# Chunked gated recurrence, then routed expert attention with residual output

A Trainium2 kernel in raw Bass, and a series of changes to it. Each change is traced through the code, then its result is given.

The recurrence stage walks 32 sequences of 512 tokens in chunks of 128, four to a sequence, in one software-pipelined loop over `steps` that every engine runs in its own queue. The sync queue loads x and ctx into the `xr` and `cin` rings and stores x1; Pool weights keys and centres values; TensorE does transposes, scores, decay logarithms, products and state updates in PSUM banks; ScalarE takes the exponentials and copies banks out; VectorE does gate steps, masking products and norms. The gate rows of sequence n go into `rows[n % 2]` as bf16 parts, and `log_inter` and `log_decay` turn them into exponents in `l_ps`. Only semaphores order the engines, with wait values computed by `log_at`, `inner`, `outer` and the `Rings` numbering. Later stages route tokens to experts, attend, project and scatter the result.

## The inputs

The reference program's inputs, by name, type and shape:

~~~text
x: float32 [32, 512, 512]
ctx_1024: float32 [32, 512, 512]
L0_xattn_igate_w: float32 [8, 1536]
L0_xattn_igate_b: float32 [8]
L0_xattn_fgate_w: float32 [8, 1536]
L0_xattn_fgate_b: float32 [8]
L0_xattn_out_w: float32 [512]
L0_ffn_attn_mask: bool [2048, 2048]
L0_ffn_Wg: float32 [512, 16]
L0_ffn_Wq: float32 [16, 512, 64]
L0_ffn_bq: float32 [16, 64]
L0_ffn_Wkv: float32 [16, 512, 128]
L0_ffn_bkv: float32 [16, 128]
L0_ffn_Wo: float32 [16, 64, 512]
L0_ffn_bo: float32 [512]
L0_ffn_ln_g: float32 [512]
L0_ffn_ln_b: float32 [512]
~~~

## The kernel

This version passes the check below. Parts that the changes do not touch are left out, as marked.

~~~python
from contextlib import ExitStack
import concourse.bass as bass
from concourse import mybir
ALU = mybir.AluOpType
ACT = mybir.ActivationFunctionType
AX = mybir.AxisListType
F32 = mybir.dt.float32
BF16 = mybir.dt.bfloat16
P = 128
MASKED = -1.0e30
LOWEST = -3.0e38
LN_EPS = 1e-5
DEN_EPS = 1e-6
class Rings:
    def __init__(self, steps, chunks):
        self.steps, self.chunks = steps, chunks
        self.transposed, self.small = {}, {}
        for g in steps:
            for kind, G in (("ctx", g + 8), ("hat", g + 8), ("x1", g - 3)):
                if 0 <= G < chunks:
                    self.transposed[kind, G] = len(self.transposed) + 1
            for slot in range(3):
# ... lines 23 to 25 left out
    def gate_key(self, g, slot):
        kind = (("gates", "columns", "logits"), ("cumsum", "g_rows", None), ("m_columns", None, None),
                ("rows", "router", None))[g % 4][slot]
        n = {"router": g // 4 - 1, "logits": g // 4 - 2}.get(kind, g // 4 + 1)
        return (kind, n) if kind and 0 <= n < self.chunks // 4 else None
def inner(G):
    return G - G // 4
def outer(G):
    return G + 1 - (G + 1) // 4
def log_at(G, kind):
    base = 3 * G - (G + 3) // 4
    if G % 4:
        return base + 1 + ("inter", 0, 1).index(kind)
    return base + 1 + kind
def after(eng, sem, value):
    if value > 0:
        eng.wait_ge(sem, value)
def recurrence_stage(nc, scope, nb, args, x1_dram, keep):
    x, ctx, consts, gate_w, gate_b, out_w, wg = args
    logits_all, rstd_all, moments = keep
    S, E = x.shape[1:]
    NC, KC, NH = S // P, E // P, 8
    DH = E // NH
    V = DH + 1
    NE = logits_all.shape[2]
    NG = 2 * NH
    GC = NG + NH
    CHUNKS = nb * NC
    AHEAD, BEHIND = 13, 5
    XR, CR, TR, HR, VR, NR = 20, 14, 9, 3, 3, 4
    steps = range(-AHEAD, CHUNKS + BEHIND)
    order = Rings(steps, CHUNKS)
    def sb(name, shape, dt=F32):
        return scope.enter_context(nc.sbuf_tensor("rec_" + name, shape, dt))
    def psum(name):
        return scope.enter_context(nc.psum_tensor("rec_" + name, [P, 4 * P], F32))
    def sem(name):
        return scope.enter_context(nc.semaphore("rec_" + name))
    xr = sb("x_ring", [P, XR, E])
    cin = sb("ctx_ring", [P, CR, E])
    xh = sb("x_hat", [P, HR, E])
    qt = sb("q_t", [P, TR, KC, P])
    kt = sb("k_t", [P, TR, KC, P])
    v1 = sb("v_one", [P, VR, NH, V])
    kw = sb("k_weighted", [P, 2, NH, DH])
    dmat = [sb(f"d{e}", [P, KC, P]) for e in range(2)]
    cmat = [sb(f"c{e}", [P, KC, P]) for e in range(2)]
    em = [sb(f"em{i}", [P, KC, P]) for i in range(2)]
    qe = [sb(f"q_inter{i}", [P, KC, P]) for i in range(2)]
    num = sb("num", [P, NR, NH, V])
    sq = sb("squares", [P, NH, DH])
    hn = [sb(f"hn{i}", [P, NH, DH]) for i in range(2)]
# ... lines 78 to 103 left out
    lnf = sb("ln_f", [P, NC, NH])
    negf = sb("neg_f", [P, NC, NH])
    logf = sb("log_f", [P, NC, NH])
    cums = sb("cums", [P, NC, NH])
    gm = sb("gm", [P, 2, NC, NH])
    rest1 = sb("rest1", [P, 2, NC, NH])
    mrow = sb("m_rows", [NH, S])
    floor = sb("floor", [NH, S])
    exarg = sb("ex_arg", [P, 2, NC, NH])
    ex = [sb(f"ex{p}", [P, 2, NC, NH]) for p in range(2)]
    rin = sb("rows_in", [P, NC, 2, 4, NH], BF16)
    rows = [sb(f"rows{p}", [P, S], BF16) for p in range(2)]
    xstat = sb("x_stat", [P, 2, 6])
    xagg = sb("x_agg", [P, 4, 2])
    xve = sb("x_ve", [P, 2])
    xrn = sb("x_rn", [P, 4, 2])
    ystat = sb("y_stat", [P, 2, 6])
    yve = sb("y_ve", [P, NC])
    dab = sb("den_abs", [P, 2, NH])
    den = sb("den", [P, 2, NH])
    dsq = sb("den_sq", [P, 2, NH])
    ssum = sb("ssum", [P, 2, NH])
    harg = sb("harg", [P, 2, NH])
    hrs = sb("hrs", [P, 2, NH])
    l_ps = psum("l_ps")
    s_ps = [psum(f"s_ps{e}") for e in range(2)]
    o_ps = [psum(f"o_ps{e}") for e in range(2)]
    u_ps = psum("u_ps")
    tp_ps = psum("tp_ps")
    sm_ps = psum("sm_ps")
    x_in = [sem(f"x_in{i}") for i in range(8)]
    c_in = [sem(f"c_in{i}") for i in range(8)]
    x1_st = [sem(f"x1_st{i}") for i in range(4)]
    const_in, setup, link_s, mean_set, means = sem("const_in"), sem("setup"), sem("setup_link"), sem("mean_set"), sem("means")
    pool_set = sem("pool_set")
    x_link, x_var, x_ve, x_pow, x_rs = sem("x_link"), sem("x_var"), sem("x_ve_done"), sem("x_pow"), sem("x_rs")
    x_hat = sem("x_hat_done")
    tp_full, tp_read = sem("tp_full"), sem("tp_read")
    sm_full, sm_read = sem("sm_full"), sem("sm_read")
    abs_done, exp_done, ln_done, logf_done = sem("abs_done"), sem("exp_done"), sem("ln_done"), sem("logf_done")
    negf_done, negm_done = sem("negf_done"), sem("negm_done")
    part0, rest0, part1, rin_done = sem("part0"), sem("rest0"), sem("part1"), sem("rin_done")
    ex_done = sem("ex_done")
    v1_done, kw_done, qe_done, dec_done = sem("v1_done"), sem("kw_done"), sem("qe_done"), sem("dec_done")
    l_full, l_read, s_full, c_done = sem("l_full"), sem("l_read"), sem("s_full"), sem("c_done")
    o_full, o_read, u_full, st_done = sem("o_full"), sem("o_read"), sem("u_full"), sem("st_done")
    dab_done, den_done, dsq_done, sq_done = sem("dab_done"), sem("den_done"), sem("dsq_done"), sem("sq_done")
    ssum_done, harg_done = sem("ssum_done"), sem("harg_done")
    hrs_done, hn_done, hw_done, x1_done = sem("hrs_done"), sem("hn_done"), sem("hw_done"), sem("x1_done")
    y_link, y_var, y_ve, y_rs = sem("y_link"), sem("y_var"), sem("y_ve_done"), sem("y_rs")
    NLOADS = 9
    def valid(G):
        return 0 <= G < CHUNKS
    def dram_tile(t, G):
        return t[G // NC, G % NC * P:(G % NC + 1) * P, :]
    def small(eng, sig, key, step=0):
        after(eng, sig, order.small[key] + step)
    block = scope.enter_context(nc.Block())
    @block.sync
    def _(sp):
        for dst, src in ((ident[:], consts[0]), (triu[:], consts[1]), (ones[:], consts[2]), (gw_in[:], gate_w),
                         (gbias[:], gate_b), (w8[:], out_w), (wr[:], wg),
                         (kt[:].rearrange("p t k s -> p (t k s)")[:, 0:16 * P], consts[4:20].rearrange("n p f -> p n f")),
                         (qt[:].rearrange("p t k s -> p (t k s)")[:, 0:5 * P], consts[20:25].rearrange("n p f -> p n f"))):
            sp.dma_start(dst, src).then_inc(const_in, 16)
        def load_x(G):
            after(sp, x_var, G - 7)
            if G >= XR:
                sp.wait_ge(x1_st[G % 4], 16 * ((G - XR) // 4 + 1))
                sp.wait_ge(y_var, G - XR + 1)
                sp.wait_ge(tp_full, order.transposed["x1", G - XR])
            sp.dma_start(xr[:, G % XR, :], dram_tile(x, G)).then_inc(x_in[G % 8], 16)
        def load_ctx(G):
            old = G - CR
            if G >= 8:
                sp.wait_ge(tp_full, order.transposed["ctx", G - 8])
            after(sp, v1_done, old + 1)
            if old >= 0:
                sp.wait_ge(kw_done, outer(old))
            sp.dma_start(cin[:, G % CR, :], dram_tile(ctx, G)).then_inc(c_in[G % 8], 16)
        def store(G):
            sp.wait_ge(x1_done, G + 1)
            after(sp, x1_st[G % 4], 16 * (G // 4))
            sp.dma_start(dram_tile(x1_dram, G), xr[:, G % XR, :]).then_inc(x1_st[G % 4], 16)
        for g in steps:
            if valid(g + 13):
                load_x(g + 13)
            if valid(g + 12):
                load_ctx(g + 12)
            if valid(g - 3):
                store(g - 3)
        for i in range(4):
            sp.wait_ge(x1_st[i], 16 * (CHUNKS // 4))
    @block.gpsimd
    def _(pool):
        nc.gpsimd.memset(mean_w[:], 1.0 / E).then_inc(mean_set, 1)
        nc.gpsimd.memset(v1[:], 1.0)
        for p in range(2):
            nc.gpsimd.memset(rows[p][:], 0.0)
        nc.gpsimd.memset(rin[:], 0.0)
        nc.gpsimd.memset(deps[:], (DH * LN_EPS) ** 0.5 * DEN_EPS)
        nc.gpsimd.memset(leps[:], LN_EPS)
        nc.gpsimd.memset(floor[:], LOWEST)
        nc.gpsimd.memset(mhalf[:], -0.5).then_inc(pool_set, 1)
        pool.wait_ge(pool_set, 1)
        pool.wait_ge(setup, 1)
        def weigh_keys(G):
            n, c = divmod(G, NC)
            pool.wait_ge(ex_done, n + 1)
            if outer(G) > 2:
                pool.wait_ge(u_full, outer(G) - 2)
            pool.wait_ge(c_in[G % 8], 16 * (G // 8 + 1))
            w = ex[n % 2][:, 0, c, :].unsqueeze(2).broadcast_to([P, NH, DH])
            nc.gpsimd.tensor_tensor(kw[:, outer(G) % 2], cin[:, G % CR, :].rearrange("p (h d) -> p h d", h=NH), w,
                                    ALU.mult).then_inc(kw_done, 1)
        def values(G):
            n, c = divmod(G, NC)
            small(pool, sm_read, ("columns", n))
            if G >= VR:
                pool.wait_ge(o_full, G - VR + 1)
                pool.wait_ge(u_full, outer(G - VR))
            pool.wait_ge(c_in[G % 8], 16 * (G // 8 + 1))
            mean = gates[n % 2][:, c, NG:GC].unsqueeze(2).broadcast_to([P, NH, DH])
            nc.gpsimd.tensor_tensor(v1[:, G % VR, :, 0:DH], cin[:, G % CR, :].rearrange("p (h d) -> p h d", h=NH), mean,
                                    ALU.subtract).then_inc(v1_done, 1)
        def input_scales(G):
            i = G % 4
            pool.wait_ge(x_ve, G // 2 + 1)
            after(pool, x_hat, G - 2)
            nc.gpsimd.tensor_tensor(xrn[:, i:i + 2, 0], xve[:], mhalf[:, 0:2], ALU.pow).then_inc(x_pow, 1)
        def head_scales(G):
            pool.wait_ge(dsq_done, G + 1)
            pool.wait_ge(ssum_done, G + 1)
            nc.gpsimd.tensor_tensor(harg[:, G % 2], dsq[:, G % 2], ssum[:, G % 2], ALU.add).then_inc(harg_done, 1)
            pool.wait_ge(harg_done, G + 1)
            after(pool, hn_done, G - 1)
            nc.gpsimd.tensor_tensor(hrs[:, G % 2], harg[:, G % 2], mhalf[:], ALU.pow).then_inc(hrs_done, 1)
        def log_forget(n):
            pool.wait_ge(ln_done, n + 1)
            pool.wait_ge(negf_done, n + 1)
            if n:
                small(pool, sm_full, ("cumsum", n - 1))
            nc.gpsimd.tensor_tensor(logf[:], negf[:], lnf[:], ALU.add).then_inc(logf_done, 1)
        def first_rest(n):
            pool.wait_ge(part0, n + 1)
            nc.gpsimd.tensor_tensor(rest1[:], gm[:], rin[:, :, :, 0, :].rearrange("p c a h -> p a c h"), ALU.subtract
                                    ).then_inc(rest0, 1)
        def second_rest(n):
            pool.wait_ge(part1, n + 1)
            nc.gpsimd.tensor_tensor(rin[:, :, :, 2, :], rest1[:].rearrange("p a c h -> p c a h"), rin[:, :, :, 1, :],
                                    ALU.subtract).then_inc(rin_done, 1)
        def out_weights(G):
            h = hn[G % 2][:].rearrange("p h d -> p (h d)")
            pool.wait_ge(hn_done, G + 1)
            nc.gpsimd.tensor_tensor(h, h, w8[:], ALU.mult).then_inc(hw_done, 1)
        def token_scales(n):
            pool.wait_ge(y_ve, n + 1)
            nc.gpsimd.tensor_tensor(rstd_all[:, :, n], yve[:], mhalf[:, 0:NC], ALU.pow).then_inc(y_rs, 1)
        for g in steps:
# ... lines 263 to 279 left out
            if 0 <= n < nb and g % 4 == 2:
                first_rest(n)
        pool.wait_ge(y_rs, nb)
    @block.tensor
    def _(pe):
# ... lines 285 to 288 left out
        mm.then_inc(means, 1)
        pe.wait_ge(setup, 1)
        pe.wait_ge(pool_set, 1)
        def turn(src, key):
            after(pe, tp_read, order.transposed[key] - 1)
            for k in range(KC):
                mm = nc.tensor.transpose(tp_ps[:, k * P:(k + 1) * P], src[:, k * P:(k + 1) * P], ident[:])
            mm.then_inc(tp_full, 1)
        def turn_ctx(G):
            pe.wait_ge(c_in[G % 8], 16 * (G // 8 + 1))
            turn(cin[:, G % CR, :], ("ctx", G))
        def turn_hat(G):
            pe.wait_ge(x_hat, G + 1)
            turn(xh[:, G % HR, :], ("hat", G))
        def turn_x1(G):
            pe.wait_ge(x1_done, G + 1)
            turn(xr[:, G % XR, :], ("x1", G))
# ... lines 306 to 348 left out
                mm = nc.tensor.transpose(sm_ps[:, 0:P], lsb[:], ident[:])
            mm.then_inc(sm_full, 1)
        def scores(g):
            t = g % TR
            pe.wait_ge(tp_read, order.transposed["hat", g])
            after(pe, c_done, 2 * g)
            for k in range(KC):
                for e in range(2):
                    r = slice(DH * e, DH * (e + 1))
                    mm = nc.tensor.matmul(s_ps[e][:, k * P:(k + 1) * P], kt[r, t, k, :], qt[r, t, k, :],
                                          start=True, stop=True)
            mm.then_inc(s_full, 1)
        def log_inter(G):
            n, c = divmod(G, NC)
            small(pe, sm_read, ("rows", n))
            after(pe, l_read, log_at(G, "inter") - 1)
            src = rows[n % 2]
            for k in range(KC):
                o = l_ps[:, k * P:(k + 1) * P]
                nc.tensor.matmul(o, sel_q[:, 0, k, :], src[:, c * P:(c + 1) * P], start=(k == 0), stop=False)
                mm = nc.tensor.matmul(o, sel_q[:, 1, k, :], src[:, c * P - 1:c * P].broadcast_to([P, P]),
                                      start=False, stop=(k == KC - 1))
            mm.then_inc(l_full, 1)
        def log_decay(G, e):
            n, c = divmod(G, NC)
            small(pe, sm_read, ("rows", n))
            after(pe, l_read, log_at(G, e) - 1)
            cols = rows[n % 2][:, c * P:(c + 1) * P]
            nc.tensor.matmul(l_ps[:], ident_bf[:], mask_bf[:].rearrange("p k s -> p (k s)"), start=True, stop=False)
            nc.tensor.matmul(l_ps[:], cols, sel_g[:, e].rearrange("p k s -> p (k s)"), start=False, stop=False)
            for k in range(KC):
                mm = nc.tensor.matmul(l_ps[:, k * P:(k + 1) * P], sel_m[:, e, k, :], cols, start=False, stop=(k == KC - 1))
            mm.then_inc(l_full, 1)
        def products(g):
            c = g % NC
            pe.wait_ge(v1_done, g + 1)
            after(pe, o_read, 2 * g)
            if c > 0:
                pe.wait_ge(qe_done, inner(g))
                pe.wait_ge(st_done, outer(g - 1))
                for k in range(KC):
                    for s in range(0, P, DH):
                        for e in range(2):
                            r = slice(DH * e, DH * (e + 1))
                            nc.tensor.matmul(o_ps[e][s:s + DH, k * V:(k + 1) * V], qe[g % 2][r, k, s:s + DH],
                                             state[r, k, :], start=(k == 0), stop=False)
            for e in range(2):
                pe.wait_ge(c_done, 2 * g + e + 1)
                for k in range(KC):
                    for s in range(0, P, DH):
                        mm = nc.tensor.matmul(o_ps[e][s:s + DH, k * V:(k + 1) * V], cmat[e][:, k, s:s + DH],
                                              v1[:, g % VR, 2 * k + e, :], start=(c == 0),
                                              stop=(c == 0 or k == KC - 1))
            mm.then_inc(o_full, 1)
        def updates(g):
            pe.wait_ge(kw_done, outer(g))
            after(pe, st_done, outer(g) - 1)
            for k in range(KC):
                for e in range(2):
                    h = 2 * k + e
                    mm = nc.tensor.matmul(u_ps[DH * e:DH * (e + 1), k * V:(k + 1) * V], kw[:, outer(g) % 2, h, :],
                                          v1[:, g % VR, h, :], start=True, stop=True)
            mm.then_inc(u_full, 1)
        for g in steps:
            last, early = g % 4 == 3, g % 2 == 0
            if valid(g) and g % 4:
                scores(g)
            if valid(g + 8):
                turn_ctx(g + 8)
            if valid(g + 1) and not last:
                log_inter(g + 1)
            if order.gate_key(g, 0) and early:
                gate_group(order.gate_key(g, 0))
            if valid(g):
                products(g)
            if order.gate_key(g, 0) and not early:
                gate_group(order.gate_key(g, 0))
            if valid(g + 8) and last:
                turn_hat(g + 8)
            if valid(g + 1) and last:
                scores(g + 1)
            if valid(g + 1):
# ... lines 431 to 446 left out
    def _(act):
        nc.scalar.preload_act_table_set("natural_log_exp_and_others")
        act.wait_ge(setup, 1)
        act.wait_ge(pool_set, 1)
        def put(dst, kind, G, scale=1.0):
            act.wait_ge(tp_full, order.transposed[kind, G])
            nc.scalar.activation(dst.rearrange("p k s -> p (k s)"), tp_ps[:], ACT.Copy, scale=scale).then_inc(tp_read, 1)
        def put_ctx(G):
            after(act, s_full, G - TR + 1)
            put(kt[:, G % TR], "ctx", G)
        def put_hat(G):
            after(act, s_full, G - TR + 1)
            if G - TR > 0:
                act.wait_ge(qe_done, inner(G - TR))
            put(qt[:, G % TR], "hat", G, DH ** -0.5)
        def put_x1(G):
            after(act, sm_full, order.small["router", G // NC - 1] if G >= NC else 0)
            put(yt[:, G % NC], "x1", G)
        def exponential(G, kind, dst):
            act.wait_ge(l_full, log_at(G, kind))
            nc.scalar.activation(dst[:].rearrange("p k s -> p (k s)"), l_ps[:], ACT.Exp).then_inc(l_read, 1)
        def inter_weights(G):
            if G >= 2:
                after(act, qe_done, inner(G - 2))
                after(act, dec_done, 2 * ((G - 2) // 4) + min((G - 2) % 4, 2))
            exponential(G, "inter", em[G % 2])
        def decay(g):
            after(act, st_done, outer(g - 1))
            act.wait_ge(l_read, log_at(g, "inter"))
            for k in range(KC):
                ins = nc.scalar.activation(decayed[:, k, :], state[:, k, :], ACT.Copy, scale=em[g % 2][:, k, P - 1:P])
            ins.then_inc(dec_done, 1)
        def decay_matrix(G, e):
            after(act, c_done, 2 * (G - 1) + e + 1)
            exponential(G, e, dmat[e])
        def numerators(g):
            act.wait_ge(o_full, g + 1)
            if g >= NR:
                act.wait_ge(hn_done, g - NR + 1)
            for e in range(2):
                nc.scalar.activation(num[:, g % NR].rearrange("p (k e) d -> p e k d", e=2)[:, e],
                                     o_ps[e][:, 0:KC * V].rearrange("p (k d) -> p k d", k=KC), ACT.Copy
                                     ).then_inc(o_read, 1)
        def sum_sizes(G):
            act.wait_ge(o_read, 2 * G + 2)
            after(act, den_done, G - 1)
            nc.scalar.activation(dab[:, G % 2], num[:, G % NR, :, DH], ACT.Abs).then_inc(dab_done, 1)
        def squares(G):
            act.wait_ge(o_read, 2 * G + 2)
            after(act, ssum_done, G)
            nc.scalar.activation(sq[:], num[:, G % NR, :, 0:DH], ACT.Square).then_inc(sq_done, 1)
        def denominators(G):
            act.wait_ge(den_done, G + 1)
            after(act, harg_done, G - 1)
            nc.scalar.activation(dsq[:, G % 2], den[:, G % 2], ACT.Square, bias=deps[:, 0:1], scale=(DH * LN_EPS) ** 0.5
                                 ).then_inc(dsq_done, 1)
        def input_variances(G):
            act.wait_ge(x_var, G + 2)
            after(act, x_pow, G // 2)
            nc.scalar.activation(xve[:], xagg[:, G % 4:G % 4 + 2, 1], ACT.Identity, bias=leps[:, 0:1]).then_inc(x_ve, 1)
        def token_variances(n):
            act.wait_ge(y_var, NC * (n + 1))
            after(act, y_rs, n)
            nc.scalar.activation(yve[:], moments[:, n, :, 1], ACT.Identity, bias=leps[:, 0:1]).then_inc(y_ve, 1)
        def parts(n, i):
            if i == 0:
                act.wait_ge(negm_done, n + 1)
                if n:
                    small(act, sm_full, ("rows", n - 1))
                nc.scalar.activation(rin[:, :, :, 0, :], gm[:].rearrange("p a c h -> p c a h"), ACT.Copy).then_inc(part0, 1)
            else:
                act.wait_ge(rest0, n + 1)
                nc.scalar.activation(rin[:, :, :, 1, :], rest1[:].rearrange("p a c h -> p c a h"), ACT.Copy
                                     ).then_inc(part1, 1)
        def normalise(G):
            act.wait_ge(x_rs, G // 2 + 1)
            if G >= HR:
                act.wait_ge(tp_full, order.transposed["hat", G - HR])
            nc.scalar.activation(xh[:, G % HR, :], xr[:, G % XR, :], ACT.Identity, bias=xrn[:, G % 4, 1:2],
                                 scale=xrn[:, G % 4, 0:1]).then_inc(x_hat, 1)
        def log_sigmoid(n):
# ... lines 528 to 531 left out
            act.wait_ge(abs_done, n + 1)
            nc.scalar.activation(lnf[:], absf[:], ACT.Exp, scale=-1.0).then_inc(exp_done, 1)
            act.wait_ge(exp_done, n + 1)
            nc.scalar.activation(lnf[:], lnf[:], ACT.Ln, bias=1.0).then_inc(ln_done, 1)
        def gate_weights(n):
            small(act, sm_read, ("m_columns", n))
            if n >= 2:
                act.wait_ge(den_done, NC * (n - 1))
                act.wait_ge(kw_done, 3 * (n - 1))
            nc.scalar.activation(ex[n % 2][:], exarg[:], ACT.Exp).then_inc(ex_done, 1)
        for g in steps:
            n = g // 4 + 1
# ... lines 544 to 580 left out
    def _(dve):
        vec = nc.vector
        k = [0]
        def link(ins):
            k[0] += 1
            ins.then_inc(link_s, 1)
            dve.wait_ge(link_s, k[0])
        raw = kt[:].rearrange("p t k s -> p (t k s)")
# ... lines 589 to 595 left out
        vec.tensor_copy(gk[:, :, NG:GC], more[:, 4 * P:4 * P + KC * NH].rearrange("p (k h) -> p k h", k=KC))
        vec.tensor_scalar(gq[:, :, 0:NG], gw_in[:, 0], DH ** 0.5, None, ALU.mult)
        vec.tensor_scalar(w8[:], w8[:], DH ** 0.5, None, ALU.mult)
        vec.tensor_copy(ident_bf[:], ident[:])
        vec.tensor_copy(mask_bf[:], more[:, 0:P].unsqueeze(1).broadcast_to([P, KC, P]))
        vec.tensor_copy(sel_g[:].rearrange(flat2), raw[:, 0:8 * P])
        vec.tensor_copy(sel_m[:].rearrange(flat2), raw[:, 8 * P:16 * P])
        m4 = raw[:, 8 * P:16 * P].rearrange("p (e k s) -> p e k s", e=2, k=KC)
        for e in range(2):
            o = slice(DH * e, DH * (e + 1))
            vec.tensor_copy(sel_q[:, 0, :, o], m4[:, e, :, o])
            vec.tensor_scalar(sel_q[:, 1, :, o], m4[:, e, :, o], -1.0, None, ALU.mult)
        vec.memset(state[:], 0.0)
        dve.wait_ge(means, 1)
        vec.tensor_tensor(wrc[:, :, 0:NE], wr[:], sm_ps[:, 0:NE].unsqueeze(1).broadcast_to([P, KC, NE]), ALU.subtract
                          ).then_inc(setup, 1)
        dve.wait_ge(setup, 1)
        dve.wait_ge(pool_set, 1)
        def weigh(g, e):
            dve.wait_ge(s_full, g + 1)
            dve.wait_ge(l_read, log_at(g, e))
            if g:
                dve.wait_ge(o_full, g)
            vec.tensor_tensor(cmat[e][:].rearrange("p k s -> p (k s)"), s_ps[e][:],
                              dmat[e][:].rearrange("p k s -> p (k s)"), ALU.mult).then_inc(c_done, 1)
        def inter_queries(G):
            dve.wait_ge(l_read, log_at(G, "inter"))
            if G >= 2:
                dve.wait_ge(o_full, G - 1)
            vec.tensor_tensor(qe[G % 2][:], qt[:, G % TR], em[G % 2][:], ALU.mult).then_inc(qe_done, 1)
        def advance(g):
            c = g % NC
            up = u_ps[:, 0:KC * V].rearrange("p (k d) -> p k d", k=KC)
            dve.wait_ge(u_full, outer(g))
            if c == 0:
# ... lines 631 to 634 left out
        def peaks(G):
            n, c = divmod(G, NC)
            dve.wait_ge(dab_done, G + 1)
            dve.wait_ge(ex_done, n + 1)
            after(dve, dsq_done, G - 1)
            vec.tensor_tensor(den[:, G % 2], dab[:, G % 2], ex[n % 2][:, 1, c, :], ALU.max).then_inc(den_done, 1)
        def variances(G):
            dve.wait_ge(sq_done, G + 1)
            after(dve, harg_done, G - 1)
            vec.tensor_reduce(ssum[:, G % 2], sq[:], AX.X, ALU.add).then_inc(ssum_done, 1)
        def head_norm(G):
            dve.wait_ge(hrs_done, G + 1)
            after(dve, x1_done, G - 1)
            vec.tensor_tensor(hn[G % 2][:], num[:, G % NR, :, 0:DH],
                              hrs[:, G % 2].unsqueeze(2).broadcast_to([P, NH, DH]), ALU.mult).then_inc(hn_done, 1)
        def input_moments(G):
            dve.wait_ge(x_in[G % 8], 16 * (G // 8 + 1))
            if G >= 4:
                dve.wait_ge(x_rs, G // 2 - 1)
            vec.bn_stats(xstat[:, G % 2, :], xr[:, G % XR, :]).then_inc(x_link, 1)
            dve.wait_ge(x_link, G + 1)
            vec.bn_aggr(xagg[:, G % 4, :], xstat[:, G % 2, :]).then_inc(x_var, 1)
        def input_offsets(G):
            i = G % 4
            dve.wait_ge(x_pow, G // 2 + 1)
            vec.tensor_scalar(xrn[:, i, 1:2], xagg[:, i, 0:1], xrn[:, i, 0:1], -1.0, ALU.mult, ALU.mult)
            vec.tensor_scalar(xrn[:, i + 1, 1:2], xagg[:, i + 1, 0:1], xrn[:, i + 1, 0:1], -1.0, ALU.mult, ALU.mult
                              ).then_inc(x_rs, 1)
        def residual(G):
            x1 = xr[:, G % XR, :]
            dve.wait_ge(hw_done, G + 1)
            vec.tensor_tensor(x1, x1, hn[G % 2][:].rearrange("p h d -> p (h d)"), ALU.add).then_inc(x1_done, 1)
        def token_moments(G):
            dve.wait_ge(x1_done, G + 1)
            vec.bn_stats(ystat[:, G % 2, :], xr[:, G % XR, :]).then_inc(y_link, 1)
            dve.wait_ge(y_link, G + 1)
            vec.bn_aggr(moments[:, G // NC, G % NC, :], ystat[:, G % 2, :]).then_inc(y_var, 1)
        flat = "p c h -> p (c h)"
        def gate_step(key):
# ... lines 674 to 676 left out
            if kind == "gates":
                vec.tensor_scalar(gsb[:], sm_ps[:, 0:P], gbias[:, 0:1], None, ALU.add).then_inc(sm_read, 1)
            elif kind == "columns":
                after(dve, v1_done, NC * (n - 1))
                vec.tensor_copy(gates[p][:].rearrange("p c g -> p (c g)"), sm_ps[:, 0:P]).then_inc(sm_read, 1)
            elif kind == "cumsum":
                vec.tensor_copy(cums[:].rearrange(flat), sm_ps[:, 0:NC * NH])
                after(dve, rest0, n)
                vec.tensor_tensor(gm[:, 0], gates[p][:, :, 0:NH], sm_ps[:, 0:NC * NH].rearrange("p (c h) -> p c h", c=NC),
                                  ALU.add).then_inc(sm_read, 1)
            elif kind == "g_rows":
                vec.tensor_tensor_scan(mrow[:], sm_ps[0:NH, :], floor[:], LOWEST, ALU.max, ALU.max
                                       ).then_inc(sm_read, 1)
            elif kind == "m_columns":
                small(dve, sm_read, ("cumsum", n))
# ... lines 692 to 694 left out
                vec.tensor_tensor(exarg[:, 0], gm[:, 0], mcol[:, 1], ALU.subtract)
                vec.tensor_tensor(exarg[:, 1], cums[:], mcol[:, 0], ALU.subtract).then_inc(sm_read, 1)
            elif kind == "rows":
                vec.tensor_copy(rows[p][0:64, :], sm_ps[0:64, 0:256].bitcast(BF16)).then_inc(sm_read, 1)
            elif kind == "router":
                vec.tensor_copy(lsb[:], sm_ps[:, 0:P]).then_inc(sm_read, 1)
            elif kind == "logits":
                vec.tensor_copy(logits_all[:, :, :, n],
                                sm_ps[:, 0:P].rearrange("p (c h) -> p c h", c=NC)[:, :, 0:NE]).then_inc(sm_read, 1)
        for g in steps:
            if valid(g):
# ... lines 706 to 747 left out
def expert_stage(nc, scope, z, keep, x1_dram, wqkv, bqkv, wo_in, vecs, consts, tables, gather, prepared, vall, att):
# ... lines 749 to 753 left out
    UNITS, RING, EARLY = NE * NC, 6, 6
    K = 4 * NE
    NI = NB + 1 + NC
    def sb(name, shape, dt=F32):
        return scope.enter_context(nc.sbuf_tensor("exp_" + name, shape, dt))
    def psum(name):
        return scope.enter_context(nc.psum_tensor("exp_" + name, [P, 4 * P], F32))
    def sem(name):
        return scope.enter_context(nc.semaphore("exp_" + name))
# ... lines 763 to 808 left out
    def _(sp):
        def weights(g):
            sp.dma_start(w[:, 4 * g:4 * g + 4], wqkv[:, 4 * g:4 * g + 4]).then_inc(w_in[g], 16)
# ... lines 812 to 815 left out
        weights(1)
        sp.dma_start(bias[:], bqkv).then_inc(b_in, 16)
        sp.wait_ge(rows_in[1], 32)
        weights(2)
# ... lines 820 to 840 left out
        def products(m):
            pool.wait_ge(q_read, m + 1)
            if m >= 4:
                pool.wait_ge(att_done, m - 3)
            q = qk[m % 4][:, :, 0:DH].unsqueeze(2).broadcast_to([P, 2, 2, DH])
            k = qk[m % 4][:, :, DH:2 * DH].unsqueeze(1).broadcast_to([P, 2, 2, DH])
            nc.gpsimd.tensor_tensor(prod[m % 4][:].rearrange("p (i j) d -> p i j d", i=2), q, k, ALU.mult
                                    ).then_inc(prod_done, 1)
# ... lines 849 to 854 left out
    def _(pe):
        pe.wait_ge(mean_set, 1)
        def weight_means(h):
            pe.wait_ge(w_in[h // 4], 16)
            if h >= 2:
                pe.wait_ge(mean_read, h - 1)
            for k in range(KC):
                mm = nc.tensor.matmul(m_ps[h % 2][:, 0:W3], mean[:], w[:, h, k, :], start=(k == 0), stop=(k == KC - 1))
            mm.then_inc(mean_full, 1)
# ... lines 864 to 884 left out
        def by_row(where, table):
            for c in range(NC):
                for j in range(4):
                    mm = nc.tensor.matmul(m_ps[0][32 * j:32 * j + 32, P * where + 32 * c:P * where + 32 * c + 32],
                                          table(c),
                                          at[:, :, j], start=True, stop=True)
            return mm
# ... lines 892 to 894 left out
        for m in range(UNITS + 1):
# ... lines 896 to 907 left out
            if m == 52:
                pe.wait_ge(out_in, 64)
                nc.tensor.matmul(m_ps[1][:, 0:KC], mean[:], bo[:], start=True, stop=True).then_inc(bo_full, 1)
            if m > 0:
                projections(m - 1)
# ... lines 913 to 915 left out
        pe.wait_ge(peak_done, 1)
        nc.tensor.matmul(m_ps[1][:, 0:K], mxb[:], ident[0:K, 0:K], start=True, stop=True).then_inc(peak_full, 1)
        pe.wait_ge(att_exp, 1)
        nc.tensor.matmul(t_ps[0][0][:, 0:NC * K], ones[:], att[:].rearrange("p c k -> p (c k)"),
                         start=True, stop=True).then_inc(sum_full, 1)
    @block.scalar
    def _(act):
        def router_exp(c):
            act.wait_ge(shifted, c + 1)
            nc.scalar.activation(probs_all[:, c], probs_all[:, c], ACT.Exp).then_inc(exp_done, 1)
        def copy_means(h):
            act.wait_ge(mean_full, h + 1)
            nc.scalar.activation(wm[:, h, :], m_ps[h % 2][:, 0:W3], ACT.Copy).then_inc(mean_read, 1)
        def evict(m):
            act.wait_ge(transposed, m + 1)
            if m >= 2:
                act.wait_ge(q_full, m - 1)
            for i in range(2):
                nc.scalar.activation(gt[m % 2][:, i].rearrange("p k s -> p (k s)"), t_ps[m % 2][i][:], ACT.Copy
                                     ).then_inc(evicted, 1)
# ... lines 936 to 955 left out
        act.wait_ge(att_shifted, 1)
        nc.scalar.activation(att[:], att[:], ACT.Exp, scale=DH ** -0.5).then_inc(att_exp, 1)
    @block.vector
    def _(dve):
        vec = nc.vector
        n = [0]
        def link(ins):
            n[0] += 1
            ins.then_inc(link_s, 1)
            dve.wait_ge(link_s, n[0])
        full = [P, NE, NB]
        iota = iotab[:, 0:NB].unsqueeze(1).broadcast_to(full)
        base = iotab[:, NB:NB + 1]
        def matches(src, value):
            link(vec.tensor_tensor(eq[:], src, value[:].unsqueeze(2).broadcast_to(full), ALU.is_equal))
        def numbered():
            link(vec.tensor_tensor(eq[:], eq[:], iota, ALU.mult))
# ... lines 973 to 1018 left out
        def centre(h):
            dve.wait_ge(mean_read, h + 1)
            vec.tensor_tensor(w[:, h], w[:, h], wm[:, h].unsqueeze(1).broadcast_to([P, KC, W3]), ALU.subtract
                              ).then_inc(centred, 1)
        def read(m):
# ... lines 1024 to 1027 left out
            for i in range(2):
# ... lines 1029 to 1031 left out
                ins = vec.scalar_tensor_tensor(qk[m % 4][:, i, :], q_ps[m % 2][:, i * W3:i * W3 + 2 * DH], rs,
                                               bias[:, h, 0:2 * DH], ALU.mult, ALU.add)
            ins.then_inc(q_read, 1)
        def logits(m):
            c, h = divmod(m, NE)
            dve.wait_ge(prod_done, m + 1)
            vec.tensor_reduce(att[:, c, 4 * h:4 * h + 4], prod[m % 4][:], AX.X, ALU.add).then_inc(att_done, 1)
# ... lines 1039 to 1086 left out
def output_stage(nc, scope, z, x1_dram, out, prepared, scatter_tables, vall, att, spare):
    colv, sgs, epsv, tokid, ident, centres = scatter_tables
    wo, lg, lb, bo = prepared
    DH, E, NE, NC, NB, KC = z.DH, z.E, z.NE, z.NC, z.NB, z.KC
    HP = NE // 2
    POS = 64
    PIECES = 2 * KC * z.S // POS
    TILES = z.S // 4
    HALVES = TILES // 4
    XR, ZR, LEAD, BEHIND = 5, 8, 18, 6
    def sb(name, shape, dt=F32):
        return scope.enter_context(nc.sbuf_tensor("out_" + name, shape, dt))
    def psum(name):
        return scope.enter_context(nc.psum_tensor("out_" + name, [P, 4 * P], F32))
    def sem(name):
        return scope.enter_context(nc.semaphore("out_" + name))
# ... lines 1103 to 1137 left out
        def load(H):
            r = H % XR
            if H >= XR:
                sp.wait_ge(o_st[r], 64 * (H // XR))
            elif H == XR - 1:
                sp.wait_ge(av_done, 4)
            for j in range(4):
                sp.dma_start(xt[r][j * NB:(j + 1) * NB], x_view[H, j]).then_inc(x_in[r], 16)
# ... lines 1146 to 1195 left out
    def sums_ahead(T):
        return 4 + sum(1 for t in range(max(T - 2, 0)) if t % 32 in (0, 4, 8, 12) and t // 32 + 1 < NC)
    def projected(u):
        return z_ps if u < 8 and u % 2 else p_ps
    @block.scalar
    def _(act):
        nc.scalar.activation(g_ps[:], lg[:], ACT.Copy).then_inc(gain_set, 1)
        def put_sums(k):
            c, n = divmod(k, 4)
            q, i = divmod(n, 2)
            act.wait_ge(at_full, k + 1)
            if c >= 2:
                act.wait_ge(p_full, 16 * (c - 1))
            nc.scalar.activation(avt[c % 2][:, 4 * q:4 * q + 4, i, :], r_ps[:].rearrange("p (h b) -> p h b", h=4), ACT.Copy
                                 ).then_inc(at_read, 1)
        def put_projection(u):
# ... lines 1212 to 1216 left out
            for e in range(2):
                nc.scalar.activation(
                    aot[S % 2][:, k].rearrange("p b (h e i) -> p b h e i", e=2, i=2)[:, :, 4 * g:4 * g + 4, e, :],
                    projected(u)[e][:].rearrange("p (h i b) -> p b h i", i=2, b=POS), ACT.Identity,
                    bias=bo[:, k:k + 1]).then_inc(p_read, 1)
        def put_rows(T):
            act.wait_ge(r_full, T + 1)
            if T >= 4:
                act.wait_ge(z_full, T - 3)
            nc.scalar.activation(ao[T % 4], r_ps[:], ACT.Copy, scale=sgs[:, T:T + 1]).then_inc(r_read, 1)
        def mark(T, part):
            H, q = divmod(T, 4)
            i = 4 * (H // 2) + q
            if part == 0:
                after(act, odd_done, i)
                nc.scalar.activation(dist[:], tokid[:], ACT.Abs, bias=colv[:, T:T + 1], scale=-1.0).then_inc(dist_done, 1)
            else:
                act.wait_ge(dist_done, i + 1)
                after(act, z_full, T - 7)
                nc.scalar.activation(odd_hot[:, q, :], dist[:], ACT.Relu, bias=1.0, scale=-1.0).then_inc(odd_done, 1)
        def square(T):
            H, q = divmod(T, 4)
            act.wait_ge(z_read, T + 1)
            act.wait_ge(square_done, T)
            if H >= 3:
                act.wait_ge(ve_done, H - 2)
            nc.scalar.activation(dump[:], zt[T % ZR][:], ACT.Square, scale=E ** -0.5,
                                 accum_out=var[(H + 1) % 3][:, q:q + 1]).then_inc(square_done, 1)
        for n in range(4):
            put_sums(n)
        for T in range(-LEAD, TILES + 1):
# ... lines 1248 to 1256 left out
            U = T + 7 - (T + 3) % 8 + q
# ... lines 1258 to 1260 left out
    def _(pe):
# ... lines 1262 to 1271 left out
        def project(u):
# ... lines 1273 to 1287 left out
            mm.then_inc(p_full, 1)
        def rows(T):
            S, t = divmod(T, 16)
            pe.wait_ge(p_read, 16 * S + 8)
# ... lines 1292 to 1298 left out
        def scatter(T):
# ... lines 1300 to 1306 left out
            after(pe, z_read, T - 1)
            nc.tensor.matmul(z_ps[T % 2][:], hot[:, q, :], ao[T % 4], start=True, stop=True).then_inc(z_full, 1)
        for n in range(4):
            sums_by_head(n)
# ... lines 1311 to 1320 left out
    def _(dve):
# ... lines 1322 to 1344 left out
        def mark(H):
            full = [P, 4, P]
            if H >= 2:
                dve.wait_ge(z_full, 4 * (H - 1))
            vec.tensor_tensor(even_hot[:], tokid[:].unsqueeze(1).broadcast_to(full),
                              colv[:, 4 * H:4 * H + 4].unsqueeze(2).broadcast_to(full), ALU.is_equal).then_inc(even_done, 1)
        def add(T):
            H, q = divmod(T, 4)
# ... lines 1353 to 1359 left out
        def scale(T):
            dve.wait_ge(z_read, T + 1)
            after(dve, out_done, T - 1)
            vec.tensor_tensor(zg_ps[T % 2][:], zt[T % ZR][:], g_ps[:], ALU.mult).then_inc(zg_done, 1)
# ... lines 1364 to 1386 left out
def program(nc, x, ctx, consts, gate_w, gate_b, out_w, wg, wqkv, bqkv, wo_in, vecs, out, x1_dram):
    NB, S, E = x.shape
    NE = wqkv.shape[1]
    z = Shapes(NB, S, E, NE, wqkv.shape[3] // 3)
    with ExitStack() as kept:
        def sb(name, shape, dt=F32):
            return kept.enter_context(nc.sbuf_tensor(name, shape, dt))
# ... lines 1394 to 1401 left out
        with ExitStack() as scope:
            gather = (scope.enter_context(nc.sbuf_tensor("rowid", [P, z.NC, NE, 2], mybir.dt.uint32)),
                      scope.enter_context(nc.sbuf_tensor("rsel", [P, z.NC, NE, 2], F32)))
# ... lines 1405 to 1430 left out
def gate_layout(igate_w, fgate_w):
    import numpy as np
    w = np.concatenate([igate_w, fgate_w], 0)
    return np.ascontiguousarray(w.reshape(16, 3, 4, 128).transpose(3, 1, 2, 0))
def gate_bias_layout(igate_b, fgate_b):
    import numpy as np
    b = np.concatenate([igate_b, fgate_b, np.zeros(16, igate_b.dtype)])
    return np.ascontiguousarray(np.tile(b, 4).reshape(128, 1))
def kernel(**inputs):
# ... lines 1440 to 1445 left out
    E, NE = wg.shape
    DH = wq.shape[2]
# ... lines 1448 to 1462 left out
    aps = [nc.dram_tensor(k, v.shape, F32, kind="ExternalInput").ap() for k, v in arrays.items()]
    shape = arrays["in_x"].shape
    out = nc.dram_tensor("out", shape, F32, kind="ExternalOutput").ap()
    x1_dram = nc.dram_tensor("x1_scratch", shape, F32, kind="Internal").ap()
# ... lines 1467 to 1469 left out
~~~

## The check

Each version is built for the chip and then run in the instruction-level simulator with its race detector on. The run must end, and the outputs must be finite and agree with the reference within bounds. A version can fail by a data race (a PSUM bank conflict among them), a semaphore race, a deadlock, NaN or inf, wrong values, a read of memory that it has not written, or a refusal by the build. The simulator fills memory that was never written with NaN and refuses most reads of bytes that still belong to an earlier tile.

## Change 1, to the kernel above

~~~diff
--- before.py
+++ after.py
@@ -52,7 +52,7 @@
     GC = NG + NH
     CHUNKS = nb * NC
     AHEAD, BEHIND = 13, 5
-    XR, CR, TR, HR, VR, NR = 20, 14, 9, 3, 3, 4
+    XR, CR, TR, HR, VR, NR = 17, 12, 9, 3, 3, 4
     steps = range(-AHEAD, CHUNKS + BEHIND)
     order = Rings(steps, CHUNKS)
     def sb(name, shape, dt=F32):
@@ -113,6 +113,8 @@
     ex = [sb(f"ex{p}", [P, 2, NC, NH]) for p in range(2)]
     rin = sb("rows_in", [P, NC, 2, 4, NH], BF16)
     rows = [sb(f"rows{p}", [P, S], BF16) for p in range(2)]
+    key_rows = sb("key_rows", [P, NH, S - P], BF16)
+    query_rows = sb("query_rows", [P, NH, S - P], BF16)
     xstat = sb("x_stat", [P, 2, 6])
     xagg = sb("x_agg", [P, 4, 2])
     xve = sb("x_ve", [P, 2])
@@ -136,6 +138,8 @@
     x1_st = [sem(f"x1_st{i}") for i in range(4)]
     const_in, setup, link_s, mean_set, means = sem("const_in"), sem("setup"), sem("setup_link"), sem("mean_set"), sem("means")
     pool_set = sem("pool_set")
+    rows_zero = sem("rows_zero")
+    spread_in = [sem(f"spread_in{p}") for p in range(2)]
     x_link, x_var, x_ve, x_pow, x_rs = sem("x_link"), sem("x_var"), sem("x_ve_done"), sem("x_pow"), sem("x_rs")
     x_hat = sem("x_hat_done")
     tp_full, tp_read = sem("tp_full"), sem("tp_read")
@@ -169,7 +173,7 @@
         def load_x(G):
             after(sp, x_var, G - 7)
             if G >= XR:
-                sp.wait_ge(x1_st[G % 4], 16 * ((G - XR) // 4 + 1))
+                sp.wait_ge(x1_st[(G - XR) % 4], 16 * ((G - XR) // 4 + 1))
                 sp.wait_ge(y_var, G - XR + 1)
                 sp.wait_ge(tp_full, order.transposed["x1", G - XR])
             sp.dma_start(xr[:, G % XR, :], dram_tile(x, G)).then_inc(x_in[G % 8], 16)
@@ -181,6 +185,14 @@
             if old >= 0:
                 sp.wait_ge(kw_done, outer(old))
             sp.dma_start(cin[:, G % CR, :], dram_tile(ctx, G)).then_inc(c_in[G % 8], 16)
+        def spread_rows(n):
+            sp.wait_ge(setup, 1)
+            small(sp, sm_read, ("rows", n))
+            if n >= 2:
+                sp.wait_ge(l_full, log_at(NC * (n - 2) + NC - 1, 1))
+            o, src = DH * (n % 2), rows[n % 2]
+            sp.dma_start(key_rows[o:o + 4], src[0:32, P:S]).then_inc(spread_in[n % 2], 16)
+            sp.dma_start(query_rows[o + 4:o + 8], src[32:64, P:S]).then_inc(spread_in[n % 2], 16)
         def store(G):
             sp.wait_ge(x1_done, G + 1)
             after(sp, x1_st[G % 4], 16 * (G // 4))
@@ -190,6 +202,8 @@
                 load_x(g + 13)
             if valid(g + 12):
                 load_ctx(g + 12)
+            if 0 <= g // 4 + 1 < nb and g % 4 == 3:
+                spread_rows(g // 4 + 1)
             if valid(g - 3):
                 store(g - 3)
         for i in range(4):
@@ -201,6 +215,8 @@
         for p in range(2):
             nc.gpsimd.memset(rows[p][:], 0.0)
         nc.gpsimd.memset(rin[:], 0.0)
+        nc.gpsimd.memset(key_rows[:], 1.0)
+        nc.gpsimd.memset(query_rows[:], 0.0).then_inc(rows_zero, 1)
         nc.gpsimd.memset(deps[:], (DH * LN_EPS) ** 0.5 * DEN_EPS)
         nc.gpsimd.memset(leps[:], LN_EPS)
         nc.gpsimd.memset(floor[:], LOWEST)
@@ -375,9 +391,17 @@
             after(pe, l_read, log_at(G, e) - 1)
             cols = rows[n % 2][:, c * P:(c + 1) * P]
             nc.tensor.matmul(l_ps[:], ident_bf[:], mask_bf[:].rearrange("p k s -> p (k s)"), start=True, stop=False)
-            nc.tensor.matmul(l_ps[:], cols, sel_g[:, e].rearrange("p k s -> p (k s)"), start=False, stop=False)
-            for k in range(KC):
-                mm = nc.tensor.matmul(l_ps[:, k * P:(k + 1) * P], sel_m[:, e, k, :], cols, start=False, stop=(k == KC - 1))
+            if c == 0:
+                nc.tensor.matmul(l_ps[:], cols, sel_g[:, e].rearrange("p k s -> p (k s)"), start=False, stop=False)
+                for k in range(KC):
+                    mm = nc.tensor.matmul(l_ps[:, k * P:(k + 1) * P], sel_m[:, e, k, :], cols, start=False,
+                                          stop=(k == KC - 1))
+            else:
+                pe.wait_ge(spread_in[n % 2], 32 * (n // 2 + 1))
+                r, s = slice(DH * (n % 2), DH * (n % 2 + 1)), slice((c - 1) * P, c * P)
+                for k in range(KC):
+                    mm = nc.tensor.matmul(l_ps[:, k * P:(k + 1) * P], key_rows[r, 2 * k + e, s], query_rows[r, 2 * k + e, s],
+                                          start=False, stop=(k == KC - 1))
             mm.then_inc(l_full, 1)
         def products(g):
             c = g % NC
@@ -605,6 +629,9 @@
             o = slice(DH * e, DH * (e + 1))
             vec.tensor_copy(sel_q[:, 0, :, o], m4[:, e, :, o])
             vec.tensor_scalar(sel_q[:, 1, :, o], m4[:, e, :, o], -1.0, None, ALU.mult)
+        dve.wait_ge(rows_zero, 1)
+        for p in range(2):
+            vec.memset(query_rows[DH * p:DH * p + 8], 1.0)
         vec.memset(state[:], 0.0)
         dve.wait_ge(means, 1)
         vec.tensor_tensor(wrc[:, :, 0:NE], wr[:], sm_ps[:, 0:NE].unsqueeze(1).broadcast_to([P, KC, NE]), ALU.subtract
~~~

The change shortens the xr and cin rings, adds key_rows and query_rows filled by spread_rows DMAs, and makes log_decay multiply slices of them for every chunk but a sequence's first. Two things are to be checked: whether each spread_rows DMA follows the memsets and the last matmuls that use its destination partitions, and whether every wait in load_x and load_ctx can be met with the shorter rings.

`spread_rows(n)` writes four partitions of key_rows from base 64·(n % 2) and four of query_rows from that base plus 4. Pool's two memsets and the vector memsets behind `dve.wait_ge(rows_zero, 1)` wrote them first; `setup` is raised by a later vector instruction, and `sp.wait_ge(setup, 1)` precedes both DMAs. The Trainium skill (GPSIMD Engine Reference) has each core finish its share before the next instruction, so the query_rows increment covers the key_rows fill. The last readers are sequence n − 2's matmuls, covered by the wait on `log_at(NC * (n - 2) + NC - 1, 1)`. Matmuls of n await 32·(n // 2 + 1), two DMAs of 16 each.

At step g, `load_x(g + 13)` reuses the slot of chunk g − 4, whose store was issued at step g − 1; the index `(G - XR) % 4` names its semaphore. `load_ctx(g + 12)` reuses chunk g's slot and awaits `values(g)`, which needs `products(g - 3)` and the load of step g − 12, and by `kw_done` the key weighting up to chunk g, which needs `updates` of an earlier chunk. Those products need a spread issued at step 4n − 1 of their own sequence, already behind. No awaited event needs a later entry of the sync queue.

Verdict: it passes the check.

Result: the version passed the check.

## Change 2, to the kernel above

~~~diff
--- before.py
+++ after.py
@@ -113,6 +113,8 @@
     ex = [sb(f"ex{p}", [P, 2, NC, NH]) for p in range(2)]
     rin = sb("rows_in", [P, NC, 2, 4, NH], BF16)
     rows = [sb(f"rows{p}", [P, S], BF16) for p in range(2)]
+    key_rows = sb("key_rows", [P, NH, S - P], BF16)
+    query_rows = sb("query_rows", [P, NH, S - P], BF16)
     xstat = sb("x_stat", [P, 2, 6])
     xagg = sb("x_agg", [P, 4, 2])
     xve = sb("x_ve", [P, 2])
@@ -201,6 +203,10 @@
         for p in range(2):
             nc.gpsimd.memset(rows[p][:], 0.0)
         nc.gpsimd.memset(rin[:], 0.0)
+        for t in (key_rows, query_rows):
+            nc.gpsimd.memset(t[:], 0.0)
+            for p in range(2):
+                nc.gpsimd.memset(t[DH * p:DH * p + 8], 1.0)
         nc.gpsimd.memset(deps[:], (DH * LN_EPS) ** 0.5 * DEN_EPS)
         nc.gpsimd.memset(leps[:], LN_EPS)
         nc.gpsimd.memset(floor[:], LOWEST)
~~~

The change allocates key_rows and query_rows beside the full-size rings and has Pool set each to zero, then set two eight-partition bands to one. Two things are to be checked: whether the recurrence stage's buffers still fit in SBUF with the two additions, and whether each band's memset is ordered after the zero memset of the same bytes.

Each new buffer holds NH·(S − P) = 8·384 bf16 elements, 6,144 bytes a partition, 12,288 for both. The rings at 20 and 14 slots of 2,048 bytes take 69,632, and the stage's printed allocations come to about 159 KiB, or 171 KiB with the additions. The usable space is about 208 KiB, so nothing printed exceeds it.

For `key_rows`, `nc.gpsimd.memset(t[:], 0.0)` writes all 128 partitions, and the next Pool instruction writes `t[0:8]`, the p = 0 band, inside those bytes. The fill carries no `then_inc`, and Pool's first wait is `pool.wait_ge(pool_set, 1)`, behind the last memset. The Trainium skill (GPSIMD Engine Reference) says consecutive Pool instructions are no barrier and completion gates only what waits on a semaphore; `head_scales` puts `pool.wait_ge(harg_done, G + 1)` between its own two instructions.

By that page core 0 serves partitions 0–7 of both memsets in turn, so a chip would leave this first band right. To the race detector they are two writes of the same key_rows bytes with no wait between them, a data race.

Verdict: it fails with a data race.

Result: the version failed with a data race.

~~~text
RaceCondition: Single-core race (core 0)
WRITE(rec_key_rows) without proper synchronization with prior op WRITE(rec_key_rows) which is Pool instruction #10, but this WRITE is only synchronized with Pool instructions through #4.
Prior Instruction I-1500 :  PL Memset out=[dt.bfloat16@rec_key_rows_set:[[3072, 128], [1, 3072]]] mode=Const constant=0 
Current Instruction I-1501 :  PL Memset out=[dt.bfloat16@rec_key_rows_set:[[3072, 8], [1, 3072]]] mode=Const constant=16256 
~~~

## Change 3, to the kernel above

~~~diff
--- before.py
+++ after.py
@@ -365,9 +365,7 @@
             src = rows[n % 2]
             for k in range(KC):
                 o = l_ps[:, k * P:(k + 1) * P]
-                nc.tensor.matmul(o, sel_q[:, 0, k, :], src[:, c * P:(c + 1) * P], start=(k == 0), stop=False)
-                mm = nc.tensor.matmul(o, sel_q[:, 1, k, :], src[:, c * P - 1:c * P].broadcast_to([P, P]),
-                                      start=False, stop=(k == KC - 1))
+                mm = nc.tensor.matmul(o, sel_q[:, 0, k, :], src[:, c * P:(c + 1) * P], start=True, stop=True)
             mm.then_inc(l_full, 1)
         def log_decay(G, e):
             n, c = divmod(G, NC)
~~~

The change removes from log_inter the matmul that uses sel_q[:, 1] and the preceding chunk's last column, and makes each remaining matmul its own group with start and stop set. Two things are to be checked: whether the four groups leave every column of l_ps valid in their shared bank, and whether the Exp in inter_weights receives the complete exponent that em requires.

The loop in `log_inter` writes four column blocks of 128 in `l_ps`, one bank, each by one matmul with `start=True, stop=True`. A later start clears the written-bits of the whole bank but not its data, as the Trainium skill (PSUM — Partial Sum Buffer) states, and no matmul accumulates onto an earlier block here. All 512 columns are valid, and `l_full` still rises once per call.

The removed matmul used `sel_q[:, 1]`, which setup fills with −1.0 times the selection in `sel_q[:, 0]`, against column c·128 − 1 broadcast over 128 columns. With r the selected row, the exponent was r[t] − r[c·128 − 1]; now it is r[t]. `exponential(G, "inter", em[G % 2])` applies Exp with no bias, so nothing supplies the missing term.

Every `em` for c > 0 is therefore multiplied by exp(r[c·128 − 1]), and no line holds that row at zero. `inter_queries` carries the factor into `qe`, and `decay` scales the state by it, while `cmat` and the key weights keep their scale. `products` sums the mismatched parts in `o_ps`, numerator and denominator columns alike, so normalisation cannot cancel it: the values are wrong.

Verdict: it gives wrong values.

Result: the version gave wrong values.

~~~text
output 0 (32, 512, 512): relative error 2.065e-01 (under 2e-2 is asked for); farthest at (8, 259, 223): 8.058591842651367 for -2.8159003257751465
~~~

## Change 4, on top of change 1

~~~diff
--- before.py
+++ after.py
@@ -186,7 +186,6 @@
                 sp.wait_ge(kw_done, outer(old))
             sp.dma_start(cin[:, G % CR, :], dram_tile(ctx, G)).then_inc(c_in[G % 8], 16)
         def spread_rows(n):
-            sp.wait_ge(setup, 1)
             small(sp, sm_read, ("rows", n))
             if n >= 2:
                 sp.wait_ge(l_full, log_at(NC * (n - 2) + NC - 1, 1))
~~~

The change removes the wait on setup from spread_rows, so that the wait on sm_read for the rows step is the first one before its DMAs. Two things are to be checked: whether that sm_read value implies that the vector engine's memsets of query_rows have completed, and whether it implies that Pool's fills of key_rows and query_rows have completed.

`sm_read` is raised by the branches of `gate_step` on the vector engine, once per kind. `gate_key` puts gates and columns of sequence 0 at step −4, cumsum and g_rows at −3, m_columns at −2 and rows at −1, so five entries precede rows 0. The loop that runs these steps stands behind `dve.wait_ge(setup, 1)`, and `setup` is raised by the `tensor_tensor` into `wrc`, issued after both `vec.memset(query_rows[DH * p:DH * p + 8], 1.0)` on a strict FIFO queue. The rows count thus implies what the removed line asked for, for n = 0 and every later n.

Before those memsets the vector engine waits for `rows_zero`, raised by Pool's query_rows fill; before any gate step it also waits for `pool_set`, raised by Pool's last memset. The key_rows fill has no increment of its own but stands just ahead over the same 128 partitions. The Trainium skill (GPSIMD Engine Reference) has each core finish its share first, and completion takes all eight cores, so the later increment covers it. Both fills precede the DMAs.

Verdict: it passes the check.

Result: the version passed the check.
